# Reworked group-norm statistics pipeline, first-step matmul interleaving, and output tail of the bidirectional scan kernel

A Trainium2 kernel in raw Bass, reviewed for correctness before it was run.

## The reference

~~~python
import numpy as np
import jax
import jax.numpy as jnp
def _softmax(x, axis=-1):
    return jax.nn.softmax(x, axis=axis)
def _gelu(x):
    return jax.nn.gelu(x, approximate=True)
def _silu(x):
    return jax.nn.silu(x)
def _sigmoid(x):
    return jax.nn.sigmoid(x)
def _layernorm(x, axis=-1, eps=1e-05):
    m = jnp.mean(x, axis=axis, keepdims=True)
    v = jnp.var(x, axis=axis, keepdims=True)
    return (x - m) / jnp.sqrt(v + eps)
def _scatter_add(tgt, idx, src, axis=0):
    return tgt.at[idx].add(src)
def _segment_sum(src, seg, n):
    return jax.ops.segment_sum(src, seg, n)
kernel_name = 'mk_conv_preact_d1_conv_nchw2048_r4_e35d4c'
def setup_inputs(seed: int=0):
    np.random.seed(seed)
    _w = jnp.asarray
    def _rec_inputs():
        import jax
        import jax.numpy as jnp
        _gk = jax.random.key(seed)
        x = -0.0004039 + 1 * jax.random.normal(jax.random.fold_in(_gk, 1), (4, 512, 32, 48), jnp.float32)
        return x
    x = _rec_inputs()
    def _L0_conv_setup():
        import jax, jax.numpy as jnp
        import numpy as np
        key = jax.random.key(seed)
        k1, k2, k3 = jax.random.split(key, 3)
        N, C, H, W = (4, 512, 32, 48)
        feature = jax.random.normal(k1, (N, C, H, W), dtype=jnp.float32)
        conv_w = jax.random.normal(k2, (C, C, 1, 9), dtype=jnp.float32) * 0.01
        conv_b = jax.random.normal(k3, (C,), dtype=jnp.float32) * 0.01
        prelu_a = jnp.asarray(0.25, dtype=jnp.float32)
        return {'feature': feature, 'conv_w': conv_w, 'conv_b': conv_b, 'prelu_a': prelu_a}
    _L0_conv_all = _L0_conv_setup()
    _L0_conv_in = {k: v for k, v in _L0_conv_all.items() if k in ('conv_w', 'conv_b', 'prelu_a')}
    del _L0_conv_all
    return {'x': x, 'L0_conv_conv_w': _L0_conv_in['conv_w'], 'L0_conv_conv_b': _L0_conv_in['conv_b'], 'L0_conv_prelu_a': _L0_conv_in['prelu_a']}
def reference(x, L0_conv_conv_w, L0_conv_conv_b, L0_conv_prelu_a):
    import jax
    import jax.numpy as jnp
    def _L0_conv_ref(feature, conv_w, conv_b, prelu_a):
        import jax, jax.numpy as jnp
        import numpy as np
        Wc = conv_w[:, :, 0, 4]
        def step(prev, x_i):
            y = jnp.einsum('oc,nch->noh', Wc, prev) + conv_b[None, :, None]
            y = jnp.where(y >= 0, y, prelu_a * y)
            cur = y + x_i
            return (cur, cur)
        x = jnp.moveaxis(feature, 3, 0)
        _, fwd_rest = jax.lax.scan(step, x[0], x[1:])
        fl = jnp.concatenate([x[0:1], fwd_rest], axis=0)
        _, bwd_rest = jax.lax.scan(step, fl[-1], fl[:-1], reverse=True)
        out = jnp.concatenate([bwd_rest, fl[-1:]], axis=0)
        return jnp.moveaxis(out, 0, 3)
    def _gn(v, G=32, eps=1e-05):
        B_, C_, H_, W_ = v.shape
        g = v.reshape(B_, G, C_ // G, H_, W_)
        m = jnp.mean(g, axis=(2, 3, 4), keepdims=True)
        s = jnp.var(g, axis=(2, 3, 4), keepdims=True)
        return ((g - m) / jnp.sqrt(s + eps)).reshape(v.shape)
    def _ln_c(v, eps=1e-06):
        m = jnp.mean(v, axis=1, keepdims=True)
        s = jnp.var(v, axis=1, keepdims=True)
        return (v - m) / jnp.sqrt(s + eps)
    def _ln_t(v, eps=1e-05):
        m = jnp.mean(v, axis=-1, keepdims=True)
        s = jnp.var(v, axis=-1, keepdims=True)
        return (v - m) / jnp.sqrt(s + eps)
    def _to_tokens(v):
        B_, C_, H_, W_ = v.shape
        return v.reshape(B_, C_, H_ * W_).transpose(0, 2, 1)
    def _from_tokens(t, like):
        B_, C_, H_, W_ = like.shape
        return t.transpose(0, 2, 1).reshape(B_, C_, H_, W_)
    x = x + _L0_conv_ref(_gn(x), L0_conv_conv_w, L0_conv_conv_b, L0_conv_prelu_a)
    return x
_drawn_inputs = setup_inputs
def setup_inputs(seed=0):
    import zlib
    import numpy as np
    out = dict(_drawn_inputs(seed))
    spreads = {}
    factors = {'L0_conv_conv_b': 8.0}
    for name, (base, spread) in spreads.items():
        noise = np.random.default_rng([zlib.crc32(name.encode()), seed]).standard_normal(out[name].shape)
        drawn = base * np.exp(spread * noise) if base else spread * noise
        out[name] = jnp.asarray(drawn.astype(out[name].dtype))
    for name, factor in factors.items():
        out[name] = (out[name] * factor).astype(out[name].dtype)
    return out
~~~

## The kernel before

This version passed the check below.

~~~python
from contextlib import ExitStack
import concourse.bass as bass
from concourse import mybir
ALU = mybir.AluOpType
ACT = mybir.ActivationFunctionType
F32 = mybir.dt.float32
P = 128
GROUP = 16
EPS = 1e-5
UNITS = [(0, 0), (0, 1), (0, 2), (0, 3), (1, 0), (1, 1), (1, 2), (2, 0), (3, 0),
         (2, 1), (3, 1), (2, 2), (3, 2), (1, 3), (2, 3), (3, 3)]
FIRST = [[(0, 0), (1, 0), (2, 0), (0, 1), (0, 2), (0, 3)],
         [(3, 0), (1, 1), (2, 1), (3, 1), (1, 2), (2, 2), (3, 2), (1, 3), (2, 3), (3, 3)]]
ORDER = [("part", 0), ("whole", 0), ("part", 1), ("part", 2), ("whole", 1), ("whole", 2), ("part", 3), ("whole", 3)]
PIECES = {13: [16, 32], 14: [32, 16], 15: [16, 16, 16]}
BY_ACT = {**{b: (0, 32) for b in range(0, 12, 2)}, 13: (0, 16), 14: (32, 48)}
BATCHES = [(0, 0, 4), (1, 0, 4), (2, 0, 4), (3, 0, 3), (3, 3, 4)]
KEEP_UP = {(9, 0): 8, (12, 0): 2, (13, 1): 2, (14, 0): 2, (14, 1): 2, (15, 0): 1}
SPREAD = [32, 32, 32, 32, 64]
EARLY = 8
CHUNK = 4
OWN = 3
LATER = 10
PER_STEP = [3, 3, 2, 2, 2, 2]
def scan_program(nc, x, w, par, out):
    KT, N, _, W, H = x.shape
    COLS = N * H
    FEAT = KT * COLS
    C = KT * P
    FWD = W - 1
    STEPS = 2 * FWD
    NBLK = KT * N
    BLK = W * H
    UNIT = 16
    FULL = UNIT * H
    LAST = len(BATCHES) - 1
    assert KT == 4 and N == 4 and W == 48 and FEAT == FULL
    with ExitStack() as ctx:
        def sb(name, shape):
            return ctx.enter_context(nc.sbuf_tensor(name, shape, F32))
        def sem(name):
            return ctx.enter_context(nc.semaphore(name))
        xin = sb("xin", [P, KT, N, W, H])
        state = sb("state", [P, W, KT, COLS])
        w_t = sb("w_t", [P, KT, C])
        above = sb("above", [P, 2, KT, COLS])
        below = sb("below", [P, 2, KT, COLS])
        same_group = sb("same_group", [P, P])
        params = sb("params", [P, KT + 1])
        centre = sb("centre", [P, P])
        negative = sb("negative", [P, KT + 1])
        minus_half = sb("minus_half", [P, N])
        eps = sb("eps", [P, 1])
        bstat = sb("bstat", [P, NBLK, 10, 3])
        chan = sb("chan", [P, KT, N, 2])
        dev2 = sb("dev2", [P, KT, N])
        var_eps = sb("var_eps", [P, KT, N])
        mean = sb("mean", [P, KT, N])
        rstd = sb("rstd", [P, KT, N])
        psum = ctx.enter_context(nc.psum_tensor("psum", [P, 8, FULL], F32))
        idle = psum[:, 5, 0:P]
        def spread(t, bank, at):
            k, n0, n1 = BATCHES[t]
            return psum[:, bank, at:at + (n1 - n0) * SPREAD[t]].rearrange("p (n r) -> p n r", n=n1 - n0)
        def gmean(t):
            return spread(t, 4, 0)
        def gdev(t):
            return spread(t, 5 if t == LAST else 4, P)
        def gvar(t):
            return spread(t, 7 if t == LAST else 6, 0)
        def pieces(b):
            return PIECES.get(b, [W])
        x_loaded = [[sem(f"x_loaded{b}_{i}") for i in range(len(pieces(b)))] for b in range(NBLK)]
        w_loaded = [sem(f"w_loaded{k}") for k in range(KT)]
        params_loaded = sem("params_loaded")
        negated = sem("negated")
        counts_step = sem("counts_step")
        counts_set = sem("counts_set")
        group_step = sem("group_step")
        group_made = sem("group_made")
        act_step = sem("act_step")
        act_stats = sem("act_stats")
        stats_done = sem("stats_done")
        chan_done = sem("chan_done")
        gmean_done = sem("gmean_done")
        dev_done = sem("dev_done")
        centre_step = sem("centre_step")
        centre_made = sem("centre_made")
        dev2_done = sem("dev2_done")
        gvar_done = sem("gvar_done")
        var_done = sem("var_done")
        last_var_done = sem("last_var_done")
        mean_kept = sem("mean_kept")
        rstd_done = sem("rstd_done")
        centred = sem("centred")
        early_done = sem("early_done")
        first_done = sem("first_done")
        norm_done = sem("norm_done")
        tile_done = sem("tile_done")
        above_done = sem("above_done")
        below_done = sem("below_done")
        part_done = sem("part_done")
        state_ready = sem("state_ready")
        out_ready = sem("out_ready")
        input_added = sem("input_added")
        early_stored = sem("early_stored")
        spare_ready = sem("spare_ready")
        stored = sem("stored")
        SROW, XROW = W * FEAT, NBLK * BLK
        def reg(eng, value, low, high):
            return value if isinstance(value, int) else eng.snap(value, min_val=low, max_val=high)
        def ready(eng, ap):
            eng.lower_ap(ap)
            return ap
        def state_tile(eng, step, o):
            return bass.AP(state, reg(eng, step * FEAT + o * COLS, 0, SROW - COLS), [[SROW, P], [1, COLS]])
        def state_step(eng, step):
            return bass.AP(state, reg(eng, step * FEAT, 0, SROW - FEAT), [[SROW, P], [H, NBLK], [1, H]])
        def xin_step(eng, step):
            return bass.AP(xin, reg(eng, step * H, 0, BLK - H), [[XROW, P], [BLK, NBLK], [1, H]])
        def source(j, forward):
            return j if forward else j * -1 + STEPS
        def target(j, forward):
            return j + 1 if forward else j * -1 + (STEPS - 1)
        def loop(eng, first, last, body):
            n = (last - first) // 2
            if n > 1:
                with eng.Fori(0, n) as turn:
                    for u in range(2):
                        body(turn * 2 + (first + u), (first + u) % 2)
                first += 2 * n
            for j in range(first, last):
                body(j, j % 2)
        def units(b):
            found = []
            begin = 0
            mine = BY_ACT.get(b, (0, 0))
            for i, size in enumerate(pieces(b)):
                w0 = begin
                begin += size
                while w0 < begin:
                    by_act = w0 == mine[0] and mine[1] > 0
                    w1 = mine[1] if by_act else w0 + UNIT
                    assert w1 <= begin
                    found.append((w0, w1, i, by_act))
                    w0 = w1
            return found
        def record(b, i):
            return sum(1 if by_act else 2 for _, _, _, by_act in units(b)[:i])
        def x_part(b, w0, w1):
            return xin[:, b // N, b % N, w0:w1, :].rearrange("p w h -> p (w h)")
        act_blocks = [b for b in range(NBLK) if any(u[3] for u in units(b))]
        spare = state[:, W - 1, :, :]
        block = ctx.enter_context(nc.Block())
        @block.sync
        def _(sp):
            for b in range(NBLK):
                w0 = 0
                for i, size in enumerate(pieces(b)):
                    sp.dma_start(xin[:, b // N, b % N, w0:w0 + size, :],
                                 x[b // N, b % N, :, w0:w0 + size, :]).then_inc(x_loaded[b][i], 16)
                    w0 += size
            for k in range(KT):
                sp.dma_start(w_t[:, k, :], w[k * P:(k + 1) * P, :]).then_inc(w_loaded[k], 16)
            for i in range(FWD - 1):
                step = W - 1 - i
                sp.wait_ge(out_ready, i + 1)
                sp.dma_start(out[step], state[:, step, :, :]).then_inc(early_stored if i == 0 else stored, 16)
            sp.wait_ge(spare_ready, KT)
            sp.dma_start(out[1], spare).then_inc(stored, 16)
            sp.wait_ge(state_ready, 4 * (STEPS - 1) + KT - 1)
            sp.dma_start(out[0, :, 0:KT - 1, :], state[:, 0, 0:KT - 1, :]).then_inc(stored, 16)
            sp.wait_ge(state_ready, 4 * STEPS)
            sp.dma_start(out[0, :, KT - 1, :], state[:, 0, KT - 1, :]).then_inc(stored, 16)
            sp.wait_ge(early_stored, 16)
            sp.wait_ge(stored, 16 * (FWD + 1))
        @block.tensor
        def _(pe):
            def spread_over(t, values):
                k, n0, n1 = BATCHES[t]
                return values[:, k, n0:n1].unsqueeze(2).to_broadcast([P, n1 - n0, SPREAD[t]])
            def group_means(t):
                pe.wait_ge(chan_done, t + 1)
                means = spread_over(t, chan[:, :, :, 0])
                if t < LAST:
                    if t > 0:
                        pe.wait_ge(mean_kept, t)
                    nc.tensor.matmul(gmean(t), same_group[:, :], means, start=True, stop=True)
                nc.tensor.matmul(gdev(t), centre[:, :], means, start=True, stop=True).then_inc(dev_done, 1)
                if 0 < t < LAST:
                    pe.wait_ge(var_done, t)
                nc.tensor.matmul(gvar(t), same_group[:, :], spread_over(t, chan[:, :, :, 1]), start=True, stop=False)
                if t == LAST:
                    pe.wait_ge(mean_kept, t)
                    nc.tensor.matmul(gmean(t), same_group[:, :], means, start=True, stop=True).then_inc(gmean_done, 1)
            def group_variances(t):
                pe.wait_ge(dev2_done, t + 1)
                nc.tensor.matmul(gvar(t), same_group[:, :], spread_over(t, dev2),
                                 start=False, stop=True).then_inc(gvar_done, 1)
            def keep_up(b, i):
                pe.wait_ge(x_loaded[b][i], 16)
                with pe.Fori(0, KEEP_UP[b, i]):
                    for _ in range(2):
                        nc.tensor.matmul(idle, same_group[:, :], same_group[:, :], start=True, stop=True)
            def first_units(units):
                for k, o in units:
                    if o == 0:
                        pe.wait_ge(w_loaded[k], 16)
                        if k < KT - 1:
                            pe.wait_ge(early_done, k * (EARLY // CHUNK) + 1)
                        else:
                            pe.wait_ge(first_done, 1)
                    mm = nc.tensor.matmul(psum[:, o, 0:COLS], w_t[:, k, o * P:(o + 1) * P], state[:, 0, k, :],
                                          start=k == 0, stop=k == KT - 1)
                    if k == KT - 1:
                        mm.then_inc(tile_done, 1)
            pe.wait_ge(group_made, 1)
            pe.wait_ge(centre_made, 1)
            for t in range(2):
                group_means(t)
                group_variances(t)
            keep_up(9, 0)
            group_means(2)
            group_variances(2)
            for b, i in ((12, 0), (13, 1), (14, 0), (14, 1), (15, 0)):
                keep_up(b, i)
            for t in (3, 4):
                group_means(t)
                group_variances(t)
            first_units(FIRST[0])
            first_units(FIRST[1])
            def slot(forward):
                def body(j, par):
                    xs = [ready(pe, state_tile(pe, source(j, forward), k)) for k in range(KT)]
                    before = [reg(pe, j * 4 + (k - 3), 1, 4 * STEPS) for k in range(KT)]
                    seen = set()
                    for k, o in UNITS:
                        if k not in seen:
                            seen.add(k)
                            pe.wait_ge(state_ready, before[k])
                        mm = nc.tensor.matmul(psum[:, 4 * par + o, 0:COLS], w_t[:, k, o * P:(o + 1) * P],
                                              xs[k], start=k == 0, stop=k == 3)
                        if k == 3:
                            mm.then_inc(tile_done, 1)
                return body
            loop(pe, 1, FWD, slot(True))
            loop(pe, FWD, STEPS, slot(False))
        @block.scalar
        def _(act):
            act.dma_start(params[:, :], par[:, :]).then_inc(params_loaded, 16)
            act.wait_ge(counts_set, 4)
            junk = state[:, W - 2:W, :, :].rearrange("p w k c -> p (w k c)")
            def unit_stats(nth):
                b = act_blocks[nth]
                i, (w0, w1, piece, _) = next((i, u) for i, u in enumerate(units(b)) if u[3])
                rec = bstat[:, b, record(b, i), :]
                size = (w1 - w0) * H
                act.wait_ge(x_loaded[b][piece], 16)
                nc.scalar.activation(junk[:, 0:size], x_part(b, w0, w1), ACT.Identity, scale=1.0 / size,
                                     accum_out=rec[:, 1:2]).then_inc(act_step, 1)
                act.wait_ge(act_step, nth + 1)
                nc.scalar.activation(junk[:, 0:size], x_part(b, w0, w1), ACT.Square, scale=-1.0, bias=rec[:, 1:2],
                                     accum_out=rec[:, 2:3]).then_inc(act_stats, 1)
                act.wait_ge(act_stats, nth + 1)
            def group_values(t):
                k, n0, n1 = BATCHES[t]
                act.wait_ge(dev_done, t + 1)
                nc.scalar.activation(dev2[:, k, n0:n1], gdev(t)[:, :, 0], ACT.Square).then_inc(dev2_done, 1)
                nc.scalar.activation(mean[:, k, n0:n1], gmean(t)[:, :, 0], ACT.Identity).then_inc(mean_kept, 1)
                act.wait_ge(gvar_done, t + 1)
                nc.scalar.activation(var_eps[:, k, n0:n1], gvar(t)[:, :, 0], ACT.Identity,
                                     bias=eps[:, 0:1]).then_inc(var_done, 1)
            unit_stats(0)
            act.wait_ge(params_loaded, 16)
            nc.scalar.mul(negative[:, :], params[:, :], -1.0).then_inc(negated, 1)
            unit_stats(1)
            unit_stats(2)
            group_values(0)
            unit_stats(3)
            unit_stats(4)
            group_values(1)
            unit_stats(5)
            group_values(2)
            unit_stats(6)
            unit_stats(7)
            group_values(3)
            act.wait_ge(negated, 1)
            def body(j, par):
                nth = [reg(act, j * 4 + (o + 1), 1, 4 * STEPS) for o in range(KT)]
                for o in range(KT):
                    act.wait_ge(tile_done, nth[o])
                    z = psum[:, 4 * par + o, 0:COLS]
                    nc.scalar.activation(above[:, par, o, :], z, ACT.Relu, bias=params[:, o:o + 1],
                                         scale=1.0).then_inc(above_done, 1)
                    nc.scalar.activation(below[:, par, o, :], z, ACT.Relu, bias=negative[:, o:o + 1],
                                         scale=-1.0).then_inc(below_done, 1)
            loop(act, 0, STEPS, body)
        @block.vector
        def _(dve):
            def unit_stats(b, i):
                w0, w1, piece, _ = units(b)[i]
                dve.wait_ge(x_loaded[b][piece], 16)
                return nc.vector.bn_stats(bstat[:, b, record(b, i):record(b, i) + 2, :].rearrange("p r v -> p (r v)"),
                                          x_part(b, w0, w1))
            def block_stats(b):
                for i, u in enumerate(units(b)):
                    if not u[3]:
                        last = unit_stats(b, i)
                last.then_inc(stats_done, 1)
            def channel_stats(b):
                dve.wait_ge(stats_done, b + 1)
                if b in act_blocks:
                    dve.wait_ge(act_stats, act_blocks.index(b) + 1)
                used = record(b, len(units(b)))
                return nc.vector.bn_aggr(chan[:, b // N, b % N, :],
                                         bstat[:, b, 0:used, :].rearrange("p r v -> p (r v)"))
            def normalise(n, k, w0, w1):
                return nc.vector.tensor_scalar(
                    state[:, w0:w1, k, n * H:(n + 1) * H], xin[:, k, n, w0:w1, :],
                    mean[:, k, n:n + 1], rstd[:, k, n:n + 1], ALU.subtract, ALU.mult)
            dve.wait_ge(counts_set, 4)
            for b in range(NBLK - 2):
                block_stats(b)
                if b % N != 0:
                    channel_stats(b - 1)
                if b % N == N - 1:
                    channel_stats(b).then_inc(chan_done, 1)
            b = NBLK - 1
            block_stats(b - 1)
            channel_stats(b - 2)
            unit_stats(b, 0)
            unit_stats(b, 1)
            channel_stats(b - 1).then_inc(chan_done, 1)
            unit_stats(b, 2).then_inc(stats_done, 1)
            channel_stats(b).then_inc(chan_done, 1)
            k, n = KT - 1, N - 1
            dve.wait_ge(dev_done, LAST + 1)
            nc.vector.tensor_scalar(dev2[:, k, n:N], gdev(LAST)[:, :, 0], gdev(LAST)[:, :, 0], None,
                                    ALU.mult).then_inc(dev2_done, 1)
            dve.wait_ge(gmean_done, 1)
            nc.vector.tensor_copy(mean[:, k, n:N], gmean(LAST)[:, :, 0]).then_inc(mean_kept, 1)
            dve.wait_ge(gvar_done, LAST + 1)
            nc.vector.tensor_scalar(var_eps[:, k, n:N], gvar(LAST)[:, :, 0], EPS, None,
                                    ALU.add).then_inc(last_var_done, 1)
            dve.wait_ge(mean_kept, LAST + 1)
            dve.wait_ge(rstd_done, LAST)
            for m in range(n):
                normalise(m, k, 0, OWN)
            dve.wait_ge(rstd_done, LAST + 1)
            normalise(n, k, 0, OWN).then_inc(first_done, 1)
            def slot(forward):
                def body(j, par):
                    sts = [ready(dve, state_tile(dve, target(j, forward), o)) for o in range(KT)]
                    nth = [reg(dve, j * 4 + (o + 1), 1, 4 * STEPS) for o in range(KT)]
                    def part(o):
                        dve.wait_ge(above_done, nth[o])
                        nc.vector.tensor_tensor(sts[o], above[:, par, o, :], sts[o], ALU.add).then_inc(part_done, 1)
                    def whole(o):
                        dve.wait_ge(part_done, nth[o])
                        dve.wait_ge(below_done, nth[o])
                        nc.vector.scalar_tensor_tensor(sts[o], below[:, par, o, :], negative[:, KT:KT + 1], sts[o],
                                                       ALU.mult, ALU.add).then_inc(state_ready, 1)
                    for what, o in ORDER:
                        (part if what == "part" else whole)(o)
                return body
            later = [(n, k, w0, w0 + LATER) for w0 in range(EARLY, W, LATER) for k in range(KT) for n in range(N)]
            assert (W - EARLY) % LATER == 0
            per_step = list(PER_STEP)
            while sum(per_step) < len(later):
                per_step.append(2)
            beside = len(per_step)
            def normalise_more(first, last):
                for q, (n, k, w0, w1) in enumerate(later[first:last]):
                    ins = normalise(n, k, w0, w1)
                    if (first + q + 1) % NBLK == 0:
                        ins.then_inc(norm_done, 1)
            dve.wait_ge(first_done, 1)
            dve.wait_ge(early_done, (KT - 1) * (EARLY // CHUNK))
            dve.wait_ge(negated, 1)
            for j in range(beside):
                if j + 1 == OWN:
                    dve.wait_ge(early_done, (KT - 1) * (EARLY // CHUNK) + 1)
                if j + 1 >= EARLY and (j + 1 - EARLY) % LATER == 0:
                    chunks = 1 + (j + 1 - EARLY) // LATER
                    assert sum(per_step[:j]) >= chunks * NBLK, "normalised too late"
                    dve.wait_ge(norm_done, chunks)
                slot(True)(j, j % 2)
                normalise_more(sum(per_step[:j]), sum(per_step[:j + 1]))
            dve.wait_ge(norm_done, len(later) // NBLK)
            loop(dve, beside, FWD, slot(True))
            def add_input(step):
                place = ready(dve, state_step(dve, step))
                return nc.vector.tensor_tensor(place, place, ready(dve, xin_step(dve, step)), ALU.add)
            def slot_out(j, par):
                slot(False)(j, par)
                add_input(source(j, False)).then_inc(out_ready, 1)
            add_input(0).then_inc(input_added, 1)
            dve.wait_ge(input_added, 1)
            loop(dve, FWD, STEPS - 1, slot_out)
            slot(False)(STEPS - 1, (STEPS - 1) % 2)
        @block.gpsimd
        def _(pool):
            nc.gpsimd.memset(bstat[:, :, :, :], float(FULL)).then_inc(counts_step, 1)
            pool.wait_ge(counts_step, 1)
            nc.gpsimd.memset(bstat[:, 0:12:2, 0, 0:1], float(2 * FULL)).then_inc(counts_set, 2)
            nc.gpsimd.memset(minus_half[:, :], -0.5).then_inc(counts_set, 1)
            nc.gpsimd.memset(eps[:, :], EPS).then_inc(counts_set, 1)
            groups = same_group[:, :].rearrange("p (a b) -> p a b", b=GROUP)
            nc.gpsimd.memset(same_group[:, :], 1.0 / GROUP).then_inc(group_step, 1)
            pool.wait_ge(group_step, 1)
            nc.gpsimd.affine_select(out=groups, in_=groups, compare_op=ALU.is_ge, fill=0.0, base=0,
                                    pattern=[[-GROUP, P // GROUP], [0, GROUP]],
                                    channel_multiplier=1).then_inc(group_step, 1)
            pool.wait_ge(group_step, 2)
            nc.gpsimd.affine_select(out=groups, in_=groups, compare_op=ALU.is_ge, fill=0.0, base=GROUP - 1,
                                    pattern=[[GROUP, P // GROUP], [0, GROUP]],
                                    channel_multiplier=-1).then_inc(group_made, 1)
            pool.wait_ge(group_made, 1)
            nc.gpsimd.tensor_scalar(centre[:, :], same_group[:, :], -1.0, None, ALU.mult).then_inc(centre_step, 1)
            pool.wait_ge(centre_step, 1)
            nc.gpsimd.affine_select(out=centre[:, :], in_=centre[:, :], compare_op=ALU.not_equal,
                                    fill=1.0 - 1.0 / GROUP, base=0, pattern=[[-1, P]],
                                    channel_multiplier=1).then_inc(centre_made, 1)
            pool.wait_ge(counts_set, 4)
            def scale(t):
                k, n0, n1 = BATCHES[t]
                pool.wait_ge(*((last_var_done, 1) if t == LAST else (var_done, t + 1)))
                nc.gpsimd.tensor_tensor(rstd[:, k, n0:n1], var_eps[:, k, n0:n1], minus_half[:, n0:n1],
                                        ALU.pow).then_inc(rstd_done, 1)
            def normalise(k, w0, w1, nth):
                steps = slice(w0, w1)
                to = state[:, steps, k, :].rearrange("p w (n h) -> p w n h", n=N)
                means, rstds = (v[:, k, :].unsqueeze(1).unsqueeze(3).to_broadcast([P, w1 - w0, N, H]) for v in (mean, rstd))
                nc.gpsimd.tensor_tensor(to, xin[:, k, :, steps, :].rearrange("p n w h -> p w n h"), means,
                                        ALU.subtract).then_inc(centred, 1)
                pool.wait_ge(centred, nth)
                nc.gpsimd.tensor_tensor(to, to, rstds, ALU.mult).then_inc(early_done, 1)
            nth = 0
            for t in range(KT - 1):
                scale(t)
                pool.wait_ge(mean_kept, t + 1)
                pool.wait_ge(rstd_done, t + 1)
                for c in range(EARLY // CHUNK):
                    nth += 1
                    normalise(t, c * CHUNK, (c + 1) * CHUNK, nth)
            scale(LAST - 1)
            scale(LAST)
            pool.wait_ge(mean_kept, LAST + 1)
            pool.wait_ge(rstd_done, LAST + 1)
            normalise(KT - 1, OWN, EARLY, nth + 1)
            pool.wait_ge(early_stored, 16)
            for o in range(KT):
                pool.wait_ge(state_ready, 4 * (STEPS - 2) + o + 1)
                nc.gpsimd.tensor_tensor(spare[:, o, :].rearrange("p (n h) -> p n h", n=N),
                                        state[:, 1, o, :].rearrange("p (n h) -> p n h", n=N),
                                        xin[:, o, :, 1, :], ALU.add).then_inc(spare_ready, 1)
def kernel(**inputs):
    import numpy as np
    import concourse.bacc as bacc
    from concourse.bass_utils import run_bass_kernel_spmd
    x = np.asarray(inputs["x"])
    N, C, H, W = x.shape
    KT = C // P
    taps = np.asarray(inputs["L0_conv_conv_w"])
    bias = np.asarray(inputs["L0_conv_conv_b"]).reshape(KT, P).T
    slope = np.broadcast_to(np.asarray(inputs["L0_conv_prelu_a"]).reshape(1, 1), (P, 1))
    arrays = {
        "in_x": x.reshape(N, KT, P, H, W).transpose(1, 0, 2, 4, 3),
        "in_w": taps[:, :, 0, taps.shape[3] // 2].T,
        "in_par": np.concatenate([bias, slope], axis=1),
    }
    arrays = {name: np.ascontiguousarray(a) for name, a in arrays.items()}
    nc = bacc.Bacc("TRN2", target_bir_lowering=False, num_devices=1, dynamic_dma_scratch_size=1024)
    aps = [nc.dram_tensor(name, a.shape, mybir.dt.from_np(a.dtype), kind="ExternalInput").ap()
           for name, a in arrays.items()]
    out = nc.dram_tensor("out_y", (W, P, KT, N * H), F32, kind="ExternalOutput").ap()
    scan_program(nc, *aps, out)
    r = run_bass_kernel_spmd(nc, [arrays], core_ids=[0])
    y = r.results[0]["out_y"].reshape(W, P, KT, N, H)
    return np.ascontiguousarray(y.transpose(3, 2, 1, 4, 0).reshape(N, C, H, W))
~~~

## The change

The change shortens the path from the last input load to the first scan step. Group means and the channel-variance part of the group variances now come from one matmul per batch into a shared PSUM bank, and the first step's early matmuls are slotted between the last two statistics batches. The remaining normalisation of the fourth channel block moves from the Pool engine to the Vector engine. At the end of the backward scan the last three output steps are written to already stored state slots, so their stores overlap the remaining work.

~~~diff
--- before.py
+++ after.py
@@ -8,21 +8,27 @@
 GROUP = 16
 EPS = 1e-5
 UNITS = [(0, 0), (0, 1), (0, 2), (0, 3), (1, 0), (1, 1), (1, 2), (2, 0), (3, 0),
          (2, 1), (3, 1), (2, 2), (3, 2), (1, 3), (2, 3), (3, 3)]
-FIRST = [[(0, 0), (1, 0), (2, 0), (0, 1), (0, 2), (0, 3)],
-         [(3, 0), (1, 1), (2, 1), (3, 1), (1, 2), (2, 2), (3, 2), (1, 3), (2, 3), (3, 3)]]
+LAST_UNITS = [(0, 0), (0, 1), (1, 0), (1, 1), (2, 0), (2, 1), (3, 0), (3, 1),
+              (0, 2), (1, 2), (2, 2), (3, 2), (0, 3), (1, 3), (2, 3), (3, 3)]
+FIRST = [[(0, 0)], [(0, 1)],
+         [(1, 0), (0, 2), (0, 3), (1, 1), (2, 0), (1, 2), (2, 1),
+          (3, 0), (3, 1), (2, 2), (3, 2), (1, 3), (2, 3), (3, 3)]]
 ORDER = [("part", 0), ("whole", 0), ("part", 1), ("part", 2), ("whole", 1), ("whole", 2), ("part", 3), ("whole", 3)]
 PIECES = {13: [16, 32], 14: [32, 16], 15: [16, 16, 16]}
 BY_ACT = {**{b: (0, 32) for b in range(0, 12, 2)}, 13: (0, 16), 14: (32, 48)}
+LAST_ORDER = [(what, o) for o in range(4) for what in ("part", "whole")]
 BATCHES = [(0, 0, 4), (1, 0, 4), (2, 0, 4), (3, 0, 3), (3, 3, 4)]
-KEEP_UP = {(9, 0): 8, (12, 0): 2, (13, 1): 2, (14, 0): 2, (14, 1): 2, (15, 0): 1}
-SPREAD = [32, 32, 32, 32, 64]
+KEEP_UP = {(9, 0): 8, (12, 0): 2, (13, 1): 2, (14, 0): 2, (14, 1): 2}
+SPREAD = [16, 16, 16, 32, 64]
 EARLY = 8
 CHUNK = 4
+APART = 3
 OWN = 3
 LATER = 10
-PER_STEP = [3, 3, 2, 2, 2, 2]
+AHEAD = 2
+PER_STEP = [3, 3, 3, 3, 2, 2, 2]
 def scan_program(nc, x, w, par, out):
     KT, N, _, W, H = x.shape
     COLS = N * H
     FEAT = KT * COLS
@@ -60,15 +66,18 @@
         psum = ctx.enter_context(nc.psum_tensor("psum", [P, 8, FULL], F32))
         idle = psum[:, 5, 0:P]
         def spread(t, bank, at):
             k, n0, n1 = BATCHES[t]
-            return psum[:, bank, at:at + (n1 - n0) * SPREAD[t]].rearrange("p (n r) -> p n r", n=n1 - n0)
+            size = (n1 - n0) * SPREAD[t]
+            return psum[:, bank, at:at + 2 * size].rearrange("p (v n r) -> p v n r", v=2, n=n1 - n0)
+        def gsums(t):
+            return spread(t, 7 if t == LAST else 6, 0)
         def gmean(t):
-            return spread(t, 4, 0)
+            return gsums(t)[:, 0]
+        def gvar(t):
+            return gsums(t)[:, 1]
         def gdev(t):
-            return spread(t, 5 if t == LAST else 4, P)
-        def gvar(t):
-            return spread(t, 7 if t == LAST else 6, 0)
+            return spread(t, 5 if t == LAST else 4, P)[:, 0]
         def pieces(b):
             return PIECES.get(b, [W])
         x_loaded = [[sem(f"x_loaded{b}_{i}") for i in range(len(pieces(b)))] for b in range(NBLK)]
         w_loaded = [sem(f"w_loaded{k}") for k in range(KT)]
@@ -81,9 +90,8 @@
         act_step = sem("act_step")
         act_stats = sem("act_stats")
         stats_done = sem("stats_done")
         chan_done = sem("chan_done")
-        gmean_done = sem("gmean_done")
         dev_done = sem("dev_done")
         centre_step = sem("centre_step")
         centre_made = sem("centre_made")
         dev2_done = sem("dev2_done")
@@ -103,9 +111,8 @@
         state_ready = sem("state_ready")
         out_ready = sem("out_ready")
         input_added = sem("input_added")
         early_stored = sem("early_stored")
-        spare_ready = sem("spare_ready")
         stored = sem("stored")
         SROW, XROW = W * FEAT, NBLK * BLK
         def reg(eng, value, low, high):
             return value if isinstance(value, int) else eng.snap(value, min_val=low, max_val=high)
@@ -149,9 +156,9 @@
             return sum(1 if by_act else 2 for _, _, _, by_act in units(b)[:i])
         def x_part(b, w0, w1):
             return xin[:, b // N, b % N, w0:w1, :].rearrange("p w h -> p (w h)")
         act_blocks = [b for b in range(NBLK) if any(u[3] for u in units(b))]
-        spare = state[:, W - 1, :, :]
+        free = {step: state[:, W - step, :, :] for step in range(1, APART + 1)}
         block = ctx.enter_context(nc.Block())
         @block.sync
         def _(sp):
             for b in range(NBLK):
@@ -161,39 +168,35 @@
                                  x[b // N, b % N, :, w0:w0 + size, :]).then_inc(x_loaded[b][i], 16)
                     w0 += size
             for k in range(KT):
                 sp.dma_start(w_t[:, k, :], w[k * P:(k + 1) * P, :]).then_inc(w_loaded[k], 16)
-            for i in range(FWD - 1):
+            for i in range(FWD):
                 step = W - 1 - i
                 sp.wait_ge(out_ready, i + 1)
-                sp.dma_start(out[step], state[:, step, :, :]).then_inc(early_stored if i == 0 else stored, 16)
-            sp.wait_ge(spare_ready, KT)
-            sp.dma_start(out[1], spare).then_inc(stored, 16)
+                sp.dma_start(out[step], free[step] if step in free else state[:, step, :, :]).then_inc(
+                    early_stored if i < APART else stored, 16)
             sp.wait_ge(state_ready, 4 * (STEPS - 1) + KT - 1)
             sp.dma_start(out[0, :, 0:KT - 1, :], state[:, 0, 0:KT - 1, :]).then_inc(stored, 16)
             sp.wait_ge(state_ready, 4 * STEPS)
             sp.dma_start(out[0, :, KT - 1, :], state[:, 0, KT - 1, :]).then_inc(stored, 16)
-            sp.wait_ge(early_stored, 16)
-            sp.wait_ge(stored, 16 * (FWD + 1))
+            sp.wait_ge(early_stored, 16 * APART)
+            sp.wait_ge(stored, 16 * (FWD - APART + 2))
         @block.tensor
         def _(pe):
             def spread_over(t, values):
                 k, n0, n1 = BATCHES[t]
                 return values[:, k, n0:n1].unsqueeze(2).to_broadcast([P, n1 - n0, SPREAD[t]])
-            def group_means(t):
+            def group_deviations(t):
                 pe.wait_ge(chan_done, t + 1)
-                means = spread_over(t, chan[:, :, :, 0])
-                if t < LAST:
-                    if t > 0:
-                        pe.wait_ge(mean_kept, t)
-                    nc.tensor.matmul(gmean(t), same_group[:, :], means, start=True, stop=True)
-                nc.tensor.matmul(gdev(t), centre[:, :], means, start=True, stop=True).then_inc(dev_done, 1)
+                nc.tensor.matmul(gdev(t), centre[:, :], spread_over(t, chan[:, :, :, 0]),
+                                 start=True, stop=True).then_inc(dev_done, 1)
+            def group_sums(t):
+                k, n0, n1 = BATCHES[t]
                 if 0 < t < LAST:
                     pe.wait_ge(var_done, t)
-                nc.tensor.matmul(gvar(t), same_group[:, :], spread_over(t, chan[:, :, :, 1]), start=True, stop=False)
-                if t == LAST:
-                    pe.wait_ge(mean_kept, t)
-                    nc.tensor.matmul(gmean(t), same_group[:, :], means, start=True, stop=True).then_inc(gmean_done, 1)
+                both = chan[:, k, n0:n1, :].rearrange("p n v -> p v n").unsqueeze(3)
+                nc.tensor.matmul(gsums(t), same_group[:, :], both.to_broadcast([P, 2, n1 - n0, SPREAD[t]]),
+                                 start=True, stop=False)
             def group_variances(t):
                 pe.wait_ge(dev2_done, t + 1)
                 nc.tensor.matmul(gvar(t), same_group[:, :], spread_over(t, dev2),
                                  start=False, stop=True).then_inc(gvar_done, 1)
@@ -216,26 +219,32 @@
                         mm.then_inc(tile_done, 1)
             pe.wait_ge(group_made, 1)
             pe.wait_ge(centre_made, 1)
             for t in range(2):
-                group_means(t)
+                group_deviations(t)
+                group_sums(t)
                 group_variances(t)
             keep_up(9, 0)
-            group_means(2)
+            group_deviations(2)
+            group_sums(2)
             group_variances(2)
-            for b, i in ((12, 0), (13, 1), (14, 0), (14, 1), (15, 0)):
+            for b, i in ((12, 0), (13, 1), (14, 0), (14, 1)):
                 keep_up(b, i)
-            for t in (3, 4):
-                group_means(t)
-                group_variances(t)
+            group_deviations(3)
+            group_sums(3)
             first_units(FIRST[0])
+            group_deviations(4)
+            group_variances(3)
+            group_sums(4)
             first_units(FIRST[1])
-            def slot(forward):
+            group_variances(4)
+            first_units(FIRST[2])
+            def slot(forward, units=UNITS):
                 def body(j, par):
                     xs = [ready(pe, state_tile(pe, source(j, forward), k)) for k in range(KT)]
                     before = [reg(pe, j * 4 + (k - 3), 1, 4 * STEPS) for k in range(KT)]
                     seen = set()
-                    for k, o in UNITS:
+                    for k, o in units:
                         if k not in seen:
                             seen.add(k)
                             pe.wait_ge(state_ready, before[k])
                         mm = nc.tensor.matmul(psum[:, 4 * par + o, 0:COLS], w_t[:, k, o * P:(o + 1) * P],
@@ -243,9 +252,10 @@
                         if k == 3:
                             mm.then_inc(tile_done, 1)
                 return body
             loop(pe, 1, FWD, slot(True))
-            loop(pe, FWD, STEPS, slot(False))
+            loop(pe, FWD, STEPS - 1, slot(False))
+            slot(False, LAST_UNITS)(STEPS - 1, (STEPS - 1) % 2)
         @block.scalar
         def _(act):
             act.dma_start(params[:, :], par[:, :]).then_inc(params_loaded, 16)
             act.wait_ge(counts_set, 4)
@@ -265,12 +275,12 @@
             def group_values(t):
                 k, n0, n1 = BATCHES[t]
                 act.wait_ge(dev_done, t + 1)
                 nc.scalar.activation(dev2[:, k, n0:n1], gdev(t)[:, :, 0], ACT.Square).then_inc(dev2_done, 1)
-                nc.scalar.activation(mean[:, k, n0:n1], gmean(t)[:, :, 0], ACT.Identity).then_inc(mean_kept, 1)
                 act.wait_ge(gvar_done, t + 1)
                 nc.scalar.activation(var_eps[:, k, n0:n1], gvar(t)[:, :, 0], ACT.Identity,
                                      bias=eps[:, 0:1]).then_inc(var_done, 1)
+                nc.scalar.activation(mean[:, k, n0:n1], gmean(t)[:, :, 0], ACT.Identity).then_inc(mean_kept, 1)
             unit_stats(0)
             act.wait_ge(params_loaded, 16)
             nc.scalar.mul(negative[:, :], params[:, :], -1.0).then_inc(negated, 1)
             unit_stats(1)
@@ -279,10 +289,10 @@
             unit_stats(3)
             unit_stats(4)
             group_values(1)
             unit_stats(5)
+            unit_stats(6)
             group_values(2)
-            unit_stats(6)
             unit_stats(7)
             group_values(3)
             act.wait_ge(negated, 1)
             def body(j, par):
@@ -336,20 +346,19 @@
             k, n = KT - 1, N - 1
             dve.wait_ge(dev_done, LAST + 1)
             nc.vector.tensor_scalar(dev2[:, k, n:N], gdev(LAST)[:, :, 0], gdev(LAST)[:, :, 0], None,
                                     ALU.mult).then_inc(dev2_done, 1)
-            dve.wait_ge(gmean_done, 1)
-            nc.vector.tensor_copy(mean[:, k, n:N], gmean(LAST)[:, :, 0]).then_inc(mean_kept, 1)
             dve.wait_ge(gvar_done, LAST + 1)
             nc.vector.tensor_scalar(var_eps[:, k, n:N], gvar(LAST)[:, :, 0], EPS, None,
                                     ALU.add).then_inc(last_var_done, 1)
+            nc.vector.tensor_copy(mean[:, k, n:N], gmean(LAST)[:, :, 0]).then_inc(mean_kept, 1)
             dve.wait_ge(mean_kept, LAST + 1)
             dve.wait_ge(rstd_done, LAST)
             for m in range(n):
                 normalise(m, k, 0, OWN)
             dve.wait_ge(rstd_done, LAST + 1)
             normalise(n, k, 0, OWN).then_inc(first_done, 1)
-            def slot(forward):
+            def slot(forward, order=ORDER):
                 def body(j, par):
                     sts = [ready(dve, state_tile(dve, target(j, forward), o)) for o in range(KT)]
                     nth = [reg(dve, j * 4 + (o + 1), 1, 4 * STEPS) for o in range(KT)]
                     def part(o):
@@ -359,46 +368,60 @@
                         dve.wait_ge(part_done, nth[o])
                         dve.wait_ge(below_done, nth[o])
                         nc.vector.scalar_tensor_tensor(sts[o], below[:, par, o, :], negative[:, KT:KT + 1], sts[o],
                                                        ALU.mult, ALU.add).then_inc(state_ready, 1)
-                    for what, o in ORDER:
+                    for what, o in order:
                         (part if what == "part" else whole)(o)
                 return body
-            later = [(n, k, w0, w0 + LATER) for w0 in range(EARLY, W, LATER) for k in range(KT) for n in range(N)]
+            later = [(n, KT - 1, OWN, EARLY) for n in range(N)]
+            later += [(n, k, w0, w0 + LATER) for w0 in range(EARLY, W, LATER) for k in range(KT) for n in range(N)]
             assert (W - EARLY) % LATER == 0
-            per_step = list(PER_STEP)
-            while sum(per_step) < len(later):
-                per_step.append(2)
-            beside = len(per_step)
+            done = [AHEAD]
+            for j in range(len(later)):
+                if done[-1] < len(later):
+                    done.append(done[-1] + (PER_STEP[j] if j < len(PER_STEP) else 2))
+            beside = len(done) - 1
             def normalise_more(first, last):
                 for q, (n, k, w0, w1) in enumerate(later[first:last]):
                     ins = normalise(n, k, w0, w1)
-                    if (first + q + 1) % NBLK == 0:
+                    if first + q == N - 1 or first + q >= N and (first + q + 1 - N) % NBLK == 0:
                         ins.then_inc(norm_done, 1)
+            normalise_more(0, AHEAD)
             dve.wait_ge(first_done, 1)
             dve.wait_ge(early_done, (KT - 1) * (EARLY // CHUNK))
             dve.wait_ge(negated, 1)
             for j in range(beside):
                 if j + 1 == OWN:
-                    dve.wait_ge(early_done, (KT - 1) * (EARLY // CHUNK) + 1)
+                    assert done[j] >= N, "normalised too late"
+                    dve.wait_ge(norm_done, 1)
                 if j + 1 >= EARLY and (j + 1 - EARLY) % LATER == 0:
                     chunks = 1 + (j + 1 - EARLY) // LATER
-                    assert sum(per_step[:j]) >= chunks * NBLK, "normalised too late"
-                    dve.wait_ge(norm_done, chunks)
+                    assert done[j] >= N + chunks * NBLK, "normalised too late"
+                    dve.wait_ge(norm_done, 1 + chunks)
                 slot(True)(j, j % 2)
-                normalise_more(sum(per_step[:j]), sum(per_step[:j + 1]))
-            dve.wait_ge(norm_done, len(later) // NBLK)
+                normalise_more(done[j], done[j + 1])
+            dve.wait_ge(norm_done, 1 + (len(later) - N) // NBLK)
             loop(dve, beside, FWD, slot(True))
             def add_input(step):
                 place = ready(dve, state_step(dve, step))
                 return nc.vector.tensor_tensor(place, place, ready(dve, xin_step(dve, step)), ALU.add)
             def slot_out(j, par):
                 slot(False)(j, par)
                 add_input(source(j, False)).then_inc(out_ready, 1)
+            def add_apart(step):
+                nc.vector.tensor_tensor(free[step].rearrange("p k (n h) -> p (k n) h", n=N), state_step(dve, step),
+                                        xin_step(dve, step), ALU.add).then_inc(out_ready, 1)
             add_input(0).then_inc(input_added, 1)
             dve.wait_ge(input_added, 1)
-            loop(dve, FWD, STEPS - 1, slot_out)
-            slot(False)(STEPS - 1, (STEPS - 1) % 2)
+            loop(dve, FWD, STEPS - APART, slot_out)
+            dve.wait_ge(early_stored, 16 * APART)
+            dve.wait_ge(state_ready, 4 * (STEPS - APART))
+            add_apart(APART)
+            for j in range(STEPS - APART, STEPS - 1):
+                slot(False)(j, j % 2)
+                dve.wait_ge(state_ready, 4 * (j + 1))
+                add_apart(target(j, False))
+            slot(False, LAST_ORDER)(STEPS - 1, (STEPS - 1) % 2)
         @block.gpsimd
         def _(pool):
             nc.gpsimd.memset(bstat[:, :, :, :], float(FULL)).then_inc(counts_step, 1)
             pool.wait_ge(counts_step, 1)
@@ -426,35 +449,31 @@
                 k, n0, n1 = BATCHES[t]
                 pool.wait_ge(*((last_var_done, 1) if t == LAST else (var_done, t + 1)))
                 nc.gpsimd.tensor_tensor(rstd[:, k, n0:n1], var_eps[:, k, n0:n1], minus_half[:, n0:n1],
                                         ALU.pow).then_inc(rstd_done, 1)
-            def normalise(k, w0, w1, nth):
-                steps = slice(w0, w1)
-                to = state[:, steps, k, :].rearrange("p w (n h) -> p w n h", n=N)
-                means, rstds = (v[:, k, :].unsqueeze(1).unsqueeze(3).to_broadcast([P, w1 - w0, N, H]) for v in (mean, rstd))
-                nc.gpsimd.tensor_tensor(to, xin[:, k, :, steps, :].rearrange("p n w h -> p w n h"), means,
-                                        ALU.subtract).then_inc(centred, 1)
+            def early(values, k, w0, w1):
+                return values[:, k, :].unsqueeze(1).unsqueeze(3).to_broadcast([P, w1 - w0, N, H])
+            def place(k, w0, w1):
+                return state[:, w0:w1, k, :].rearrange("p w (n h) -> p w n h", n=N)
+            def subtract(k, w0, w1):
+                nc.gpsimd.tensor_tensor(place(k, w0, w1), xin[:, k, :, w0:w1, :].rearrange("p n w h -> p w n h"),
+                                        early(mean, k, w0, w1), ALU.subtract).then_inc(centred, 1)
+            def multiply(k, w0, w1, nth):
                 pool.wait_ge(centred, nth)
-                nc.gpsimd.tensor_tensor(to, to, rstds, ALU.mult).then_inc(early_done, 1)
+                nc.gpsimd.tensor_tensor(place(k, w0, w1), place(k, w0, w1), early(rstd, k, w0, w1),
+                                        ALU.mult).then_inc(early_done, 1)
             nth = 0
             for t in range(KT - 1):
                 scale(t)
                 pool.wait_ge(mean_kept, t + 1)
                 pool.wait_ge(rstd_done, t + 1)
                 for c in range(EARLY // CHUNK):
+                    subtract(t, c * CHUNK, (c + 1) * CHUNK)
                     nth += 1
-                    normalise(t, c * CHUNK, (c + 1) * CHUNK, nth)
-            scale(LAST - 1)
-            scale(LAST)
-            pool.wait_ge(mean_kept, LAST + 1)
-            pool.wait_ge(rstd_done, LAST + 1)
-            normalise(KT - 1, OWN, EARLY, nth + 1)
-            pool.wait_ge(early_stored, 16)
-            for o in range(KT):
-                pool.wait_ge(state_ready, 4 * (STEPS - 2) + o + 1)
-                nc.gpsimd.tensor_tensor(spare[:, o, :].rearrange("p (n h) -> p n h", n=N),
-                                        state[:, 1, o, :].rearrange("p (n h) -> p n h", n=N),
-                                        xin[:, o, :, 1, :], ALU.add).then_inc(spare_ready, 1)
+                    if (t, c) == (KT - 2, EARLY // CHUNK - 1):
+                        scale(LAST - 1)
+                        scale(LAST)
+                    multiply(t, c * CHUNK, (c + 1) * CHUNK, nth)
 def kernel(**inputs):
     import numpy as np
     import concourse.bacc as bacc
     from concourse.bass_utils import run_bass_kernel_spmd
~~~

## The check

The check is the build for the chip, then a run in the instruction-level simulator with its race detector on. The run must end, and the outputs must be finite and agree with the reference within bounds. The ways it can end:

A. it passes
B. a data race: two accesses to the same memory (SBUF, PSUM or DRAM) that nothing orders, a PSUM bank conflict among them
C. a semaphore race: a wait that different increments can meet, or an increment or clear that is not ordered with a wait and can change what the wait sees
D. deadlock or hang: instructions wait on each other for ever, whether the build finds the cycle, the simulator stops, or the run times out
E. NaN or inf turns up in an output or on the way
F. wrong values: finite, but they differ from the reference by more than the check allows
G. a read of memory that was never written or still holds another tile's data, or an access out of bounds
H. the build refuses the kernel: no space, an operand or instruction that the hardware rules do not allow, or a check of the builder such as low-precision accumulation
I. the chip stops the program with an error

## The review, before the run

**Shared sums bank (bank 6).** `group_sums(t)` overwrites both halves after only `pe.wait_ge(var_done, t)`. ACT now reads `gmean(t)` after the increment of `var_done`, so that wait alone does not cover the mean read.
- For t=1, PE has also passed `chan_done >= 2`. That follows `channel_stats(6)`, which waits `act_stats >= 4`, which is ACT's `unit_stats(3)`, placed after `group_values(0)`.
- For t=2 the chain is `act_stats >= 6`, after `group_values(1)`. For t=3 it is `act_stats >= 8`, after `group_values(2)`.
- All three are ordered, through in-order completion that the old kernel already relied on.

**Accumulation bits.** `gsums` starts with start=True, and `group_variances` adds to the second half with start=False. No other start=True hits bank 6 or 7 in between: the interleaved units use banks 0 and 1, and `gdev(4)` uses bank 5. Means are read only after `gvar_done`, so no engine reads the bank while PE writes it. The mean half never sees stop=True, which is a small risk.

**`dev2_done`.** This semaphore has two incrementing engines: ACT for t=0..3 and DVE for the last batch.
- PE waits `dev2_done >= t + 1` in `group_variances`.
- In the old order, `group_variances(3)` consumed value 4 before the last `gdev` was issued, so DVE's increment could only be the fifth.
- The new order is `group_deviations(3)`, `group_sums(3)`, `first_units(FIRST[0])`, `group_deviations(4)`, then `group_variances(3)`.
- `dev_done` therefore reaches 5 before PE waits for `dev2_done >= 4`. DVE needs only `dev_done >= LAST + 1` to square its value and increment.
- ACT's Square for t=3 needs `dev_done >= 4`. Nothing orders it before DVE's increment. PE's `var_done >= 3` and `chan_done >= 5` reach back only to `group_values(2)` and `unit_stats(7)`.
- So value 4 can be three ACT increments plus DVE's. PE would then read `dev2[:, 3, 0:3]` before ACT has written it.
- In simulated time ACT very likely finishes first, so the numbers should be right. The ambiguity remains for the race detector. `last_var_done` is a separate semaphore for the analogous variance case, but `dev2_done` has no such split.

**`mean_kept`.** ACT's fourth increment and DVE's increment are now unordered. Pool waits only for 1, 2 and 3, all ACT's, because DVE's comes after the chain through `act_stats >= 8`. DVE waits for 5, the total. Safe.

**Deadlock.** Pool runs `scale(LAST)` before its sixth `multiply`. That needs `last_var_done`, which needs PE past `FIRST[0]` (`early_done >= 1`) and `FIRST[1]` (no wait). `FIRST[2]` needs `early_done` 3 and 5, both given before that point. No cycle.

**First and last unit orders.** Each output tile goes k=0..3, and `tile_done` comes in o order. Waits are at the first use of each k. Safe.

**Normalisation schedule.** `later` has 68 entries. `done` runs 2, 5, 8, 11, 14, 16, 18, 20, … 68, so `beside` is 31.
- `norm_done` increments at entries 3, 19, 35, 51 and 67, five in all.
- The asserts hold: done[2]=8≥4, done[7]=20≥20, done[17]=40≥36, done[27]=60≥52.

**Output tail.** The loop covers j=47..90, giving 44 `out_ready`; three `add_apart` calls make 47, which matches SP's 47 waits.
- `free` maps steps 1, 2, 3 to slots 47, 46, 45. All three are stored before reuse (`early_stored >= 48`).
- `stored` counts 44 + 2 = 46 stores, and SP waits 16·46.
- The `state_ready` waits of 364, 368 and 372 match steps 90, 91 and 92. PE and DVE both only read the source state.

**Later reuse of banks 4–7.** Step 1 waits on `state_ready`, which follows all ACT and DVE reads of the statistics. Safe.

**Shapes.** `gsums` is at most 192 columns. The moving pattern `[P, 2, n, r]` has three free dimensions. The `(k n)` merge in `add_apart` is contiguous (128 = 4·32). Everything read has been written.

Least trusted: `pe.wait_ge(dev2_done, t + 1)` for t=3.

A 14%, B 10%, C 68%, D 2%, E 1%, F 1%, G 2%, H 2%, I 0%.

Forecast: C

## The result

The version failed with a semaphore race.

~~~text
SemaphoreRace: DVE (I-778) increments semaphore 137:dev2_done from 4 to 5 and is not ordered after PE (I-257)'s wait for it >= 4, which can be met by Activation (I-606) (incremented it to 4) and also by this update: on hardware the wait may pass after either.
~~~

## The repair

A later version passed the same check. Against the failing version:

~~~diff
--- before.py
+++ after.py
@@ -95,6 +95,7 @@
         centre_step = sem("centre_step")
         centre_made = sem("centre_made")
         dev2_done = sem("dev2_done")
+        last_dev2_done = sem("last_dev2_done")
         gvar_done = sem("gvar_done")
         var_done = sem("var_done")
         last_var_done = sem("last_var_done")
@@ -197,7 +198,7 @@
                 nc.tensor.matmul(gsums(t), same_group[:, :], both.to_broadcast([P, 2, n1 - n0, SPREAD[t]]),
                                  start=True, stop=False)
             def group_variances(t):
-                pe.wait_ge(dev2_done, t + 1)
+                pe.wait_ge(*((last_dev2_done, 1) if t == LAST else (dev2_done, t + 1)))
                 nc.tensor.matmul(gvar(t), same_group[:, :], spread_over(t, dev2),
                                  start=False, stop=True).then_inc(gvar_done, 1)
             def keep_up(b, i):
@@ -346,7 +347,7 @@
             k, n = KT - 1, N - 1
             dve.wait_ge(dev_done, LAST + 1)
             nc.vector.tensor_scalar(dev2[:, k, n:N], gdev(LAST)[:, :, 0], gdev(LAST)[:, :, 0], None,
-                                    ALU.mult).then_inc(dev2_done, 1)
+                                    ALU.mult).then_inc(last_dev2_done, 1)
             dve.wait_ge(gvar_done, LAST + 1)
             nc.vector.tensor_scalar(var_eps[:, k, n:N], gvar(LAST)[:, :, 0], EPS, None,
                                     ALU.add).then_inc(last_var_done, 1)
~~~

## Which parts matter

Each of these was run through the same check:

- only the part of the repair at lines 98 to 98 (from `gvar_done = sem("gvar_done")`) of the failing version: failed with a semaphore race, as before
- the repair without its part at lines 200 to 200 (from `pe.wait_ge(dev2_done, t + 1)`) of the failing version: deadlocked ("DeadlockException: Deadlock detected! / simulate(): machine quiescent with 15 timeline(s) still parked — deadlock: /   core 0 I-1886: parked on SemWait { wait: SyncWait { sync_type: semaphore, id: 141, ant_name: Some("last_var_done"), wait_mode: sem_ge_imm, wait_value: Some(1), wait_reg: None }, receive_overhead_ns: 35 }")
- the repair without its part at lines 349 to 349 (from `ALU.mult).then_inc(dev2_done, 1)`) of the failing version: failed with a semaphore race, as before

## Why

**The fault.** `dev2_done` counts increments from two engines. ACT adds one per call of `group_values(t)`, for t = 0 to 3, on its Square. DVE adds one for the last batch, on the `tensor_scalar` that writes `dev2[:, k, n:N]`. PE reads the shared count in `group_variances` with `pe.wait_ge(dev2_done, t + 1)`.

Before the change this was sound because of PE's program order. For t = 3 PE issued its deviation matmul, then waited for `dev2_done >= 4`. Only after that did it issue the matmul of batch 4 that raises `dev_done` to 5. DVE's increment sits behind `dve.wait_ge(dev_done, LAST + 1)`, which is 5, so it could not come before PE had passed the wait for 4. The fourth increment had to be ACT's.

The change places these calls on PE:

- `group_deviations(3)`, `group_sums(3)`, `first_units(FIRST[0])`
- `group_deviations(4)`, then `group_variances(3)`

Now `dev_done` can be 5 before PE reaches its wait for 4. DVE may square its value and increment while ACT's Square for t = 3, whose own wait is `dev_done >= 4`, is still pending. Nothing orders the two. The value 4 can be four ACT increments, or three from ACT and one from DVE. Only in the first case is `dev2[:, 3, 0:3]` sure to have been written.

The message says this. Activation (I-606) raised the count to 4 in this run, and DVE (I-778) raised it from 4 to 5. DVE's update is not ordered after PE (I-257)'s wait for `>= 4`, so either could meet it. The simulated order was the harmless one.

The waits for 1, 2 and 3 are unaffected, because PE passes them before `group_deviations(4)`. The wait for 5 needs all five increments.

**The repair.** DVE's last increment goes to a new semaphore, `last_dev2_done`, and PE waits for it to reach 1 when `t == LAST`. `dev2_done` then has ACT as its only source, so 4 can mean only that ACT's fourth Square is done. This is a cure: each wait in `group_variances` now has one producer, and the new interleaving on PE is kept.

The three parts are needed together, as the runs show:

- The declaration alone leaves both increments and the wait as they were, and the race returns.
- Moving PE's wait but leaving DVE's `then_inc(dev2_done, 1)` also fails with the race, since DVE can still supply the fourth increment. By the code, `last_dev2_done` would also never rise; that run reported only the race.
- Moving DVE's increment but leaving `pe.wait_ge(dev2_done, t + 1)` deadlocks. `dev2_done` stops at 4. In code order PE's wait for 5 precedes its last `gvar_done` increment. DVE's wait for `gvar_done >= 5` precedes its `last_var_done` increment, and Pool's `scale(LAST)` waits for that. So Pool waits for DVE, DVE for PE, and PE for an increment that no longer comes. The quoted line shows the wait on `last_var_done`; the rest of the chain is read from the code.

**What has nothing to do with it.** The combined `gsums` matmul, the new spread sizes, the moved `mean` copies, the DVE normalisation schedule, `LAST_UNITS`, `LAST_ORDER` and the `add_apart` tail all stand unchanged in the version that passed.

**Not settled.** Putting `group_variances(3)` back before `group_deviations(4)` should also restore the old order, at the cost of the overlap; not run. How often DVE would come first on a chip is not shown.

## On a chip

It could do harm: if DVE's increment lands before ACT's Square for t = 3, PE can read `dev2[:, 3, 0:3]` before it is written, and the variances of three of the four samples in the last channel block can go wrong with nothing in the code to report it. This rests on the code, on the tool's words "on hardware the wait may pass after either", and on the Trainium skill's page "Trainium Architecture — The Big Picture", which says the engines run in parallel and synchronise only through semaphores. No run on a chip is shown, and ACT has a head start here, so the bad order may be rare.

## The review in hindsight

The review was right, on the exact wait and for the exact reason. The deciding step was to list the engines that increment `dev2_done`, find two, and ask what had kept them apart before: "In the old order, `group_variances(3)` consumed value 4 before the last `gdev` was issued, so DVE's increment could only be the fifth." Setting the new PE call order against that showed that the guarantee was gone.

It then looked for another path that might still order ACT's Square before DVE's increment. It traced `var_done >= 3` and `chan_done >= 5` back to `group_values(2)` and `unit_stats(7)`, and found that both stop short of `group_values(3)`. It also expected ACT to finish first in simulated time, which the message bears out (Activation made it 4), and so chose the semaphore race over wrong values. Its pointer to `last_var_done` as the split that `dev2_done` lacked is the form the repair took.

The other suspicions it closed, among them the shared sums bank, `mean_kept` and the store counts, are consistent with the repaired version passing with those lines unchanged.

## What to carry to other kernels

When instructions are reordered on one engine, list every semaphore that more than one engine increments. For each wait below the total, ask which increments can arrive before it. Such a count may have been safe only because a waiter passed one value before it released the next producer, and issuing the releasing instruction earlier can remove that order with no change to the semaphore lines. A separate semaphore per producer removed the ambiguity here, but the increment and its wait must move together: one moved without the other raced or deadlocked here.
